# A change to a kernel

A Trainium2 kernel in Tile for eight cores. Each change is traced through the code before it is run; then its result is given, and at the end why.

## The inputs

From the reference program:

~~~python
kernel_name = 'mk_hybrid_d1_jaxref_r8_80ab53'
~~~

The reference program's inputs, by name, type and shape, before any split over the cores:

~~~text
L0_attn_a_x: bfloat16 [2, 1024, 128]
L0_attn_a_Wq: bfloat16 [128, 128]
L0_attn_a_Wk: bfloat16 [128, 128]
L0_attn_a_Wv: bfloat16 [128, 128]
L0_attn_a_Wo: bfloat16 [128, 128]
L0_attn_b_W_in: bfloat16 [128, 136]
L0_attn_b_b_in: bfloat16 [136]
L0_attn_b_W_g: bfloat16 [136, 8]
L0_attn_b_b_g: bfloat16 [8]
L0_attn_b_W_out: bfloat16 [136, 128]
L0_attn_b_b_out: bfloat16 [128]
L0_ffn_gate_w: bfloat16 [16, 128]
L0_ffn_gate_bias: bfloat16 [16]
L0_ffn_gate_proj: bfloat16 [16, 176, 128]
L0_ffn_up_proj: bfloat16 [16, 176, 128]
L0_ffn_down_proj: bfloat16 [16, 128, 176]
L0_ffn_shared_gate_w: bfloat16 [352, 128]
L0_ffn_shared_up_w: bfloat16 [352, 128]
L0_ffn_shared_down_w: bfloat16 [128, 352]
~~~

## The kernel

This version passes the check below. Parts that the changes do not touch are left out, as marked.

~~~python
import numpy as np
import ml_dtypes
import concourse.bass as bass
from concourse import mybir
from concourse.libnrt import get_dma_mask_from_physical, logical_to_physical_core_id
F32 = mybir.dt.float32
F16 = mybir.dt.float16
BF16 = mybir.dt.bfloat16
ALU = mybir.AluOpType
ACTF = mybir.ActivationFunctionType
NCH = 22
NC2 = 11
NSH = 4
PSH = 88
UEV = (2, 4, 6)
CWP = (1, 2, 4, 5)
STREAM_LAG = 2
def input_shard_spec():
    return {"L0_attn_a_x": ("core_a", None, None)}
def _rope_tab(tok):
    fr = 1.0 / 10000.0 ** (np.arange(0, 8, 2, dtype=np.float64) / 8)
    ang = np.asarray(tok, np.float64)[..., None] * fr
    c, s = np.cos(ang), np.sin(ang)
    tab = np.zeros(ang.shape[:-1] + (16,))
    tab[..., 0:8:2] = c
    tab[..., 1:8:2] = c
    tab[..., 8:16:2] = -s
    tab[..., 9:16:2] = s
    return tab.astype(np.float32)
def _consts():
    p = np.arange(128)
    kv = _rope_tab(p[:, None] * 8 + np.arange(8)[None, :]).reshape(128, 128)
    own = np.zeros((8, 128, 40), np.float32)
    for r in range(8):
        q = r % 4
        own[r, :, 0:16] = _rope_tab(q * 128 + p)
        own[r, :, 16:32] = _rope_tab(512 + q * 128 + p)
        own[r, :, 32 + r] = 1.0
    ident = np.eye(128)
    cen = np.eye(128) - 1.0 / 128
    head = p // 8
# ... lines 42 to 47 left out
def kernel(tc, ins, outs):
# ... lines 49 to 54 left out
    with (
# ... lines 56 to 58 left out
        tc.sbuf_pool(name="wk", bufs=2) as wk,
        tc.psum_pool(name="pw", bufs=4) as pw,
        tc.psum_pool(name="pm", bufs=2) as pm,
        tc.psum_pool(name="py", bufs=2) as py,
    ):
        V, S, G, T = nc.vector, nc.scalar, nc.gpsimd, nc.tensor
        def ps_w(shape, dt=F32):
            return pw.tile(shape, dt, name="w", tag="w")
        def ps_m(shape, dt=F32):
            return pm.tile(shape, dt, name="m", tag="m")
        def ps_y(shape, dt=F32):
            return py.tile(shape, dt, name="y", tag="y")
        out_s = sb.tile([128, 8, 2, 128], BF16, name="out_s")
        ex_a = sb.tile([8, 8, 2], F32, name="ex_a")
        ex_b = sb.tile([8, 8, 2], F32, name="ex_b")
        S.preload_act_table_set("sqrt_and_others")
        pid = nc.sync.partition_id()
        r4 = pid % 4
        def load(q, shape, src, nm, dt=BF16):
            t = sb.tile(shape, dt, name=nm)
            q.dma_start(out=t[:], in_=src)
            return t
        w3 = sb.tile([128, 3, 128], BF16, name="w3")
# ... lines 82 to 86 left out
        sg_n = load(nc.scalar, [PSH, NSH, 128], ins["L0_ffn_shared_gate_w"].rearrange("(p c) h -> p c h", c=NSH), "sg_n")
        su_n = load(nc.scalar, [PSH, NSH, 128], ins["L0_ffn_shared_up_w"].rearrange("(p c) h -> p c h", c=NSH), "su_n")
        xo = load(nc.sync, [128, 2, 128], x[0].rearrange("(s t) h -> t s h", s=2)[bass.ds(r4 * 128, 128)], "xo")
        own = load(nc.sync, [128, 40], own_d[bass.ds(pid * 128, 128), :], "own", F32)
        wo = load(nc.gpsimd, [128, 128], ins["L0_attn_a_Wo"][:, :], "wo")
        gw = load(nc.gpsimd, [16, 128], ins["L0_ffn_gate_w"][:, :], "gw")
        gbias = load(nc.gpsimd, [128, 16], ins["L0_ffn_gate_bias"][:].partition_broadcast(128), "gbias")
        gt_n = sb.tile([128, 2, NC2, 128], BF16, name="gt_n")
        up_n = sb.tile([128, 2, NC2, 128], BF16, name="up_n")
        dn_n = sb.tile([128, 2, 8, 176], BF16, name="dn_n")
# ... lines 97 to 106 left out
        win = load(nc.gpsimd, [128, 136], ins["L0_attn_b_W_in"][:, :], "win")
        wg = load(nc.gpsimd, [128, 8], ins["L0_attn_b_W_g"][0:128, :], "wg")
        wg8 = load(nc.gpsimd, [8, 8], ins["L0_attn_b_W_g"][128:136, :], "wg8")
        wout = load(nc.gpsimd, [128, 128], ins["L0_attn_b_W_out"][0:128, :], "wout")
        wout8 = load(nc.gpsimd, [8, 128], ins["L0_attn_b_W_out"][128:136, :], "wout8")
        bin_c = load(nc.gpsimd, [128, 1], ins["L0_attn_b_b_in"][0:128].unsqueeze(1), "bin_c")
        bin8 = load(nc.gpsimd, [8, 1], ins["L0_attn_b_b_in"][128:136].unsqueeze(1), "bin8")
        bg8 = load(nc.gpsimd, [8, 1], ins["L0_attn_b_b_g"][:].unsqueeze(1), "bg8")
        bout = load(nc.gpsimd, [1, 128], ins["L0_attn_b_b_out"][:].unsqueeze(0), "bout")
        cb = pack[:, 0:208].bitcast(BF16)
        tkv = pack[:, 208:336].rearrange("p (n c) -> p n c", n=8)
        ident = cb[:, 0:128]
        cen = cb[:, 128:256]
        m128 = cb[:, 256:384]
        m16 = cb[:, 384:400]
        tb = cb[:, 400:416]
        G.memset(out_s[:], 0.0)
        V.memset(ex_a[:], 0.0)
        V.memset(ex_b[:], 0.0)
        ET = mybir.EngineType
        with (
            tc.collective(
                replica_groups=[list(range(8))], sems=4, shared_outs=[out_s[:], ex_a[:], ex_b[:]]
            ) as cc,
            tc.manual_schedule(engines={ET.PE, ET.DVE, ET.Activation, ET.Pool}),
        ):
            mhalf = sb.tile([128, 1], F32, name="mhalf")
            V.memset(mhalf[:], -0.5)
            eps5 = sb.tile([128, 1], F32, name="eps5")
            V.memset(eps5[:], 1e-5)
            ones1 = sb.tile([1, 128], F16, name="ones1")
            V.memset(ones1[:], 1.0)
            zer = sb.tile([8, 128], F32, name="zer")
            V.memset(zer[:], 0.0)
            s5 = [sb.tile([8, 2, 5], F32, name="s5a"), sb.tile([8, 2, 5], F32, name="s5b")]
            V.memset(s5[0][:], 0.0)
            g8 = [sb.tile([128, 2, 8], F32, name=f"g8_{i}") for i in range(3)]
            for t in g8:
                V.memset(t[:], -1e30)
            vo = sb.tile([128, 8, 129], F16, name="vo")
            V.memset(vo[:, :, 128:129], 1.0)
            xT = sb.tile([128, 8, 128], BF16, name="xT")
# ... lines 149 to 151 left out
            ident16 = sb.tile([128, 128], F16, name="ident16")
            S.copy(out=ident16[:], in_=ident)
            ident32 = sb.tile([128, 128], F32, name="ident32")
# ... lines 155 to 159 left out
            wkv = sb.tile([128, 3, 128], F16, name="wkv")
            wq = sb.tile([128, 2, 128], F16, name="wq")
            S.copy(out=wkv[:, 1, 0::2], in_=pwc[:, 1, 1::2])
            S.copy(out=wkv[:, 1, 1::2], in_=pwc[:, 1, 0::2])
            def stats(src, n, nm):
                st = sb.tile([128, n, 6], F32, name="st" + nm)
                for i in range(n):
                    V.bn_stats(out=st[:, i, :], in_=src[:, i, :])
                d = sb.tile([128, n], F32, name="d" + nm)
                V.tensor_tensor(d[:], st[:, :, 1], st[:, :, 4], ALU.subtract)
                V.scalar_tensor_tensor(out=d[:], in0=d[:], scalar=0.25, in1=d[:], op0=ALU.mult, op1=ALU.mult)
                m = sb.tile([128, n], F32, name="m2" + nm)
                V.tensor_tensor(m[:], st[:, :, 2], st[:, :, 5], ALU.add)
                V.scalar_tensor_tensor(out=d[:], in0=m[:], scalar=1.0 / 128, in1=d[:], op0=ALU.mult, op1=ALU.add)
                rs = sb.tile([128, n], F32, name="rs" + nm)
# ... lines 175 to 180 left out
            tkr = sb.tile([128, 8, 16], F32, name="tkr")
            V.tensor_tensor(tkr[:], tkv, rskv[:].unsqueeze(2).to_broadcast([128, 8, 16]), ALU.mult)
            gT = sb.tile([128, NCH + NSH, 128], BF16, name="gT")
            uT = sb.tile([128, NCH + NSH, 128], BF16, name="uT")
            dT = sb.tile([128, NCH + NSH, 128], BF16, name="dT")
            def evac(dst, src, e):
                if e is S:
                    S.copy(out=dst, in_=src)
                else:
                    V.tensor_copy(out=dst, in_=src)
            def tr_block(dst, src, a, c0, c1, e):
                pt = ps_w([128, 8, 128], BF16)
                for c in range(c0, c1):
                    T.transpose(pt[:, c - c0, :], src[:, c, :], ident)
                evac(dst[:, a * NC2 + c0 : a * NC2 + c1, :], pt[:, 0 : c1 - c0, :], e)
            k16 = sb.tile([128, 8, 128], F16, name="k16")
            vk = ps_y([128, 129])
            def kv_mm(n):
                pk = ps_w([128, 3, 128])
                T.matmul(pk[:].rearrange("p a b -> p (a b)"), lhsT=xT[:, n, :], rhs=wkv[:].rearrange("p a b -> p (a b)"), start=True, stop=True)
                return pk
            t12 = [sb.tile([128, 4, 2, 128], F16, name=f"t12_{h}") for h in range(2)]
            ks = [sb.tile([128, 4, 128], F16, name=f"ks_{h}") for h in range(2)]
            def kv_ev(n, pk):
                V.tensor_tensor(
                    t12[n // 4][:, n % 4, :, :].rearrange("p a (h e) -> p a h e", e=8),
                    pk[:, 0:2, :].rearrange("p a (h e) -> p a h e", e=8),
                    tkr[:, n, :].rearrange("p (a e) -> p a e", a=2).unsqueeze(2).to_broadcast([128, 2, 16, 8]),
                    ALU.mult,
                )
                S.activation(vo[:, n, 0:128], pk[:, 2, :], ACTF.Copy, scale=rskv[:, n : n + 1])
            xoT = sb.tile([128, 2, 128], BF16, name="xoT")
# ... lines 213 to 226 left out
            for n in range(4):
                T.matmul(vk[:], lhsT=k16[:, n, :], rhs=vo[:, n, :], start=(n == 0), stop=False)
# ... lines 229 to 231 left out
            for n in range(4, 8):
                T.matmul(vk[:], lhsT=k16[:, n, :], rhs=vo[:, n, :], start=False, stop=(n == 7))
            V.reciprocal(rso[:], rso[:])
            tor = sb.tile([128, 2, 16], F32, name="tor")
# ... lines 236 to 239 left out
            q12 = sb.tile([128, 2, 2, 128], F16, name="q12")
# ... lines 241 to 250 left out
            qs = sb.tile([128, 2, 128], F16, name="qs")
            V.tensor_tensor(qs[:], q12[:, :, 0, :], q12[:, :, 1, :], ALU.add)
            V.tensor_scalar(qs[:], qs[:], 0.0, None, ALU.max)
            m16s = sb.tile([128, 144], F16, name="m16s")
# ... lines 255 to 266 left out
            qT = sb.tile([128, 2, 128], F16, name="qT")
# ... lines 268 to 272 left out
            den = sb.tile([128, 2, 16], F32, name="den")
            V.tensor_scalar(den[:], pn[:, :, 128:144], 1e-6 / 1024, None, ALU.add)
            V.reciprocal(den[:], den[:])
            at = sb.tile([128, 2, 128], F16, name="at")
# ... lines 277 to 285 left out
            atT = sb.tile([128, 2, 128], F16, name="atT")
# ... lines 287 to 291 left out
            x1 = sb.tile([128, 2, 128], F32, name="x1")
            V.tensor_tensor(x1[:], pa[:], xo[:], ALU.add)
            gwT = sb.tile([128, 16], F32, name="gwT")
            b2 = sb.tile([128, 16], F32, name="b2")
            def gate_weights():
                pg = ps_m([128, 16], BF16)
                T.transpose(pg[:], gw[:], ident[0:16, 0:16])
                V.tensor_copy(out=gwT[:], in_=pg[:])
                V.tensor_scalar(b2[:], gbias[:], 0.5, None, ALU.add)
            wfold = sb.tile([128, 136], F16, name="wfold")
            hb = sb.tile([8, 1], F32, name="hb")
            bs32 = sb.tile([8, 1], F32, name="bs32")
            bo = sb.tile([1, 128], F16, name="bo")
            def fold_recur():
                pwi = ps_m([128, 136], BF16)
                T.transpose(pwi[:, 0:128], win[:, 0:128], ident)
                winT = sb.tile([128, 128], BF16, name="winT")
                S.copy(out=winT[:], in_=pwi[:, 0:128])
                yield
                pwi8 = ps_m([8, 128], BF16)
                T.transpose(pwi8[:], win[:, 128:136], ident)
                winT8 = sb.tile([8, 128], BF16, name="winT8")
                S.copy(out=winT8[:], in_=pwi8[:])
                yield
                pf = ps_m([128, 128 + 8])
                T.matmul(pf[:, 0:128], lhsT=winT[:], rhs=wout[:], start=True, stop=True)
                T.matmul(pf[:, 128:136], lhsT=winT[:], rhs=wg[:], start=True, stop=False)
                T.matmul(pf[:, 128:136], lhsT=winT8[:], rhs=wg8[:], start=False, stop=True)
                S.copy(out=wfold[:], in_=pf[:])
                yield
                pb = ps_m([8, 136])
                T.matmul(pb[0:8, 0:1], lhsT=wg[:], rhs=bin_c[:], start=True, stop=False)
                T.matmul(pb[0:8, 0:1], lhsT=wg8[:], rhs=bin8[:], start=False, stop=True)
                T.matmul(pb[0:1, 8:136], lhsT=bin_c[:], rhs=wout[:], start=True, stop=True)
                yield
                V.tensor_tensor(hb[:], pb[0:8, 0:1], bg8[:], ALU.add)
                V.tensor_tensor(bo[:], pb[0:1, 8:136], bout[:], ALU.add)
                G.tensor_scalar(hb[:], hb[:], 0.5, None, ALU.mult)
                G.tensor_copy(out=bs32[:], in_=bin8[:])
                yield
            def layernorm(src, dst, n):
                st = wk.tile([128, 2, 6], F32, name="lst", tag="lst")
                mv = wk.tile([128, 2, 2], F32, name="lmv", tag="lmv")
                ve = wk.tile([128, 2], F32, name="lve", tag="lve")
                for i in range(n):
                    V.bn_stats(out=st[:, i, :], in_=src[:, i, :])
                for i in range(n):
                    V.bn_aggr(out=mv[:, i, :], in_=st[:, i, :])
                V.tensor_scalar(ve[:, 0:n], mv[:, 0:n, 1], 1e-5, None, ALU.add)
                G.tensor_tensor(ve[:, 0:n], ve[:, 0:n], mhalf[:].to_broadcast([128, n]), ALU.pow)
                yield
                for i in range(n):
                    V.tensor_scalar(dst[:, i, :], src[:, i, :], mv[:, i, 0:1], ve[:, i : i + 1], ALU.subtract, ALU.mult)
                yield
            def prep(xin, n, gi, H):
                g8t = g8[gi]
                xn = wk.tile([128, 2, 128], F32, name="xn", tag="xn")
                yield from layernorm(xin, xn, n)
                pt = ps_m([128, n, 128])
                for i in range(n):
                    T.transpose(pt[:, i, :], xn[:, i, :], ident32[:])
                xh = wk.tile([128, n, 128], F16, name="xh", tag=f"xh{n}")
                S.copy(out=xh[:], in_=pt[:])
                xf = wk.tile([128, n, 128], F32, name="xf", tag=f"xf{n}")
                V.tensor_copy(out=xf[:], in_=pt[:])
                for i in range(n):
                    H[i]["xh"] = xh[:, i, :]
                yield
                pl = ps_m([128, n, 16])
                for i in range(n):
                    T.matmul(pl[:, i, :], lhsT=xf[:, i, :], rhs=gwT[:], start=True, stop=True)
                t = wk.tile([128, 2, 16], F32, name="t", tag="t")
                S.activation(t[:, 0:n, :], pl[:], ACTF.Tanh, scale=0.5)
                yield
                sf = wk.tile([128, 2, 16], F32, name="sf", tag="sf")
                V.scalar_tensor_tensor(out=sf[:, 0:n, :], in0=t[:, 0:n, :], scalar=0.5, in1=b2[:].unsqueeze(1).to_broadcast([128, n, 16]), op0=ALU.mult, op1=ALU.add)
                s1 = wk.tile([128, 2, 16], F32, name="s1", tag="s1")
                G.tensor_scalar(s1[:, 0:n, :], t[:, 0:n, :], 1.0, None, ALU.add)
                prs = sf[:, 0:n, :].rearrange("p s (g b) -> p (s g) b", b=2)
                hi = wk.tile([128, 2, 4, 2], F32, name="hi", tag="hi")
                hif = hi[:, 0:n].rearrange("p s g a -> p (s g a)")
                V.tensor_tensor(hif, prs[:, :, 0], prs[:, :, 1], ALU.max)
                pp = wk.tile([128, 2, 4, 2], F32, name="pp", tag="pp")
                ppf = pp[:, 0:n].rearrange("p s g a -> p (s g a)")
                V.tensor_tensor(ppf, prs[:, :, 0], prs[:, :, 1], ALU.add)
                pmx = wk.tile([128, 2, 4], F32, name="pmx", tag="pmx")
                V.tensor_tensor(pmx[:, 0:n], pp[:, 0:n, :, 0], pp[:, 0:n, :, 1], ALU.max)
                hs = wk.tile([128, 2, 4], F32, name="hs", tag="hs")
# ... lines 380 to 382 left out
                v8 = wk.tile([128, 2, 8], F32, name="v8", tag="v8")
                for i in range(n):
                    V.max(out=v8[:, i, :], in_=g8t[:, i, :])
                tm = wk.tile([128, 2, 16], F32, name="tm", tag="tm")
# ... lines 387 to 395 left out
                v8b = wk.tile([128, 2, 8], F32, name="v8b", tag="v8b")
                for i in range(n):
                    V.max(out=v8b[:, i, :], in_=tm[:, i, :])
                sm = wk.tile([128, 2], F32, name="sm", tag="sm")
# ... lines 400 to 406 left out
                cwx = wk.tile([128, 2, 16, 16], F16, name="cwx", tag="cwx")
# ... lines 408 to 414 left out
                cwb = wk.tile([128, n, 2, 128], F16, name="cwb", tag=f"cwb{n}")
# ... lines 416 to 419 left out
            GROUPS = [(NCH, NCH + NSH, PSH)]
            GROUPS += [(a * NC2 + c, a * NC2 + min(c + 4, NC2), 128) for a in range(2) for c in range(0, NC2, 4)]
            def head(h, gi):
# ... lines 423 to 431 left out
                sg = wk.tile([128, 4, 128], F16, name="sg", tag="sg", bufs=4)
                S.activation(sg[0:P, 0:n, :], pg[0:P, 0:n, :], ACTF.Silu)
                ac = wk.tile([128, 4, 128], F16, name="ac", tag="ac", bufs=10)
                if gi in UEV:
                    u16 = wk.tile([128, 4, 128], F16, name="u16", tag="u16", bufs=3)
# ... lines 437 to 441 left out
            def weight(h, gi, ac):
                if gi == 0:
                    return
                c0, c1, P = GROUPS[gi]
                E = G if gi in CWP else V
                cwa = h["cwb"][:, c0 // NC2, :]
                E.tensor_tensor(ac[:, 0 : c1 - c0, :], ac[:, 0 : c1 - c0, :], cwa.unsqueeze(1).to_broadcast([128, c1 - c0, 128]), ALU.mult)
            def tail(h, gi, ac):
                c0, c1, P = GROUPS[gi]
                if gi == 0:
                    h["y"] = ps_y([128, 128])
                for c in range(c0, c1):
                    T.matmul(
                        h["y"][:], lhsT=ac[0:P, c - c0, :], rhs=dT[0:P, c, :],
                        start=(gi == 0 and c == c0), stop=(gi == len(GROUPS) - 1 and c == c1 - 1),
                    )
            sides = []
            def advance(k=1):
                for _ in range(k):
                    for g in list(sides):
                        try:
                            next(g)
                        except StopIteration:
                            sides.remove(g)
            def run_ffn(H, done, k, extra=None):
                todo = [(h, gi) for h in range(len(H)) for gi in range(len(GROUPS))]
                wait_w, wait_t = [], []
                step = 0
                while todo or wait_w or wait_t:
                    if extra:
                        extra(step)
                    ready_t = [e for e in wait_t if e[0] <= step]
                    if todo:
                        h, gi = todo[0]
                        while "xh" not in H[h]:
                            advance()
                        todo.pop(0)
                        ac = head(H[h], gi)
                        wait_w.append((h, gi, ac))
                    if not todo:
                        while wait_w and "cwb" not in H[wait_w[0][0]]:
                            advance()
                    keep = 1 if todo else 0
                    m = 0
                    while len(wait_w) > keep and m < 3 and (wait_w[0][1] == 0 or "cwb" in H[wait_w[0][0]]):
                        h, gi, ac = wait_w.pop(0)
                        weight(H[h], gi, ac)
                        wait_t.append((step + 1, h, gi, ac))
                        m += 1
                    for e in ready_t:
                        wait_t.remove(e)
                        _, h, gi, ac = e
                        tail(H[h], gi, ac)
                        if gi == len(GROUPS) - 1:
                            done(h)
                    advance(k)
                    step += 1
            LP = [None, None]
            x1p = [None, None]
            x2 = [None, None]
            def recur(y, i):
                xin = sb.tile([128, 1, 128], F32, name=f"x1p_{i}")
                x1p[i] = xin
                V.tensor_tensor(xin[:, 0, :], y[:], x1[:, i, :], ALU.add)
                xn = wk.tile([128, 1, 128], F16, name="xnb", tag="xnb")
                yield from layernorm(xin, xn, 1)
                pt = ps_m([128, 128], F16)
                T.transpose(pt[:], xn[:, 0, :], ident16[:])
                xnT = wk.tile([128, 128], F16, name="xnT", tag="xnT")
                S.copy(out=xnT[:], in_=pt[:])
                yield
                pz = ps_m([8, 2, 128])
                T.matmul(pz[:, 0, :], lhsT=wfold[:, 128:136], rhs=xnT[:], start=True, stop=True)
                T.matmul(pz[:, 1, :], lhsT=win[:, 128:136], rhs=xnT[:], start=True, stop=True)
                tg = wk.tile([8, 128], F32, name="tg", tag="tg")
                S.activation(tg[:], pz[:, 0, :], ACTF.Tanh, bias=hb[:], scale=0.5)
                yield
                g = wk.tile([8, 128], F32, name="g", tag="g")
                V.tensor_scalar(g[:], tg[:], 0.5, 0.5, ALU.mult, ALU.add)
                og = wk.tile([8, 128], F32, name="og", tag="og")
                V.tensor_scalar(og[:], tg[:], -0.5, 0.5, ALU.mult, ALU.add)
                V.scalar_tensor_tensor(out=og[:], in0=pz[:, 1, :], scalar=bs32[:], in1=og[:], op0=ALU.add, op1=ALU.mult)
                lp = wk.tile([8, 128, 2], F32, name="lp", tag="lp")
                V.tensor_tensor_scan(out=lp[:, :, 0], data0=g[:], data1=zer[:], initial=1.0, op0=ALU.mult, op1=ALU.add)
                V.tensor_tensor_scan(out=lp[:, :, 1], data0=g[:], data1=og[:], initial=0.0, op0=ALU.mult, op1=ALU.add)
                LP[i] = lp
                yield
                ex = (ex_a, ex_b)[i]
                inc = cc.remote_dma_broadcast_einops(ex[:], lp[:, 127, :], remote_sem=cc.sems[i], repeat="R p f -> S p R f")
                cc.wait_inc(cc.sems[i], inc, acquire=[ex[:]])
                for _ in range(EXW[i]):
                    yield
                s = s5[i]
                if i == 1:
                    G.tensor_copy(out=s[:, :, 0], in_=s5[0][:, :, 4])
                for b in range(2):
                    V.tensor_tensor_scan(
                        out=s[:, b, 1:5], data0=ex[:, 4 * b : 4 * b + 4, 0], data1=ex[:, 4 * b : 4 * b + 4, 1],
                        initial=0.0 if i == 0 else s[:, b, 0:1], op0=ALU.mult, op1=ALU.add,
                    )
                si = wk.tile([8, 1], F32, name="si", tag="si")
                jk = wk.tile([8, 2, 4], F32, name="jk", tag="jk")
                V.scalar_tensor_tensor(
                    out=jk[:], in0=s[:, :, 0:4], scalar=1.0,
                    in1=own[0:8, 32:40].rearrange("p (a b) -> p a b", a=2),
                    op0=ALU.mult, op1=ALU.mult, accum_out=si[:],
                )
                stt = wk.tile([8, 128], F16, name="stt", tag="stt")
                V.scalar_tensor_tensor(out=stt[:], in0=lp[:, :, 0], scalar=si[:], in1=lp[:, :, 1], op0=ALU.mult, op1=ALU.add)
                po = ps_m([128, 128])
                T.matmul(po[:], lhsT=xnT[:], rhs=wfold[:, 0:128], start=True, stop=False)
                T.matmul(po[:], lhsT=ones1[:], rhs=bo[:], start=False, stop=False)
                T.matmul(po[:], lhsT=stt[:], rhs=wout8[:], start=False, stop=True)
                yield
                t = sb.tile([128, 1, 128], F32, name=f"x2_{i}")
                V.tensor_tensor(t[:, 0, :], po[:], xin[:, 0, :], ALU.add)
                x2[i] = t
                yield from prep(t, 1, 1 + i, [H2[i]])
            o16 = [None, None]
            def send(i):
                for arm in tc.SwitchCoreId([mybir.EngineType.Pool]):
                    rank = arm.logical % 8
                    base = arm.logical - rank
                    phys = logical_to_physical_core_id(base, arm.node_id_4)
                    mask = get_dma_mask_from_physical(int(arm) % 128, phys)
                    cc.remote_dma(
                        out_s[:, rank, i, :], o16[i][:], remote_sem=cc.sems[2 + i],
                        pid=phys % 8, routing_id=arm.pa.rid, dma_engine_mask=mask,
                    )
                    if rank == 0:
                        tot = 0
                        for rr in range(8):
                            p2 = logical_to_physical_core_id(base + rr, arm.node_id_4)
                            tot += bin(get_dma_mask_from_physical(p2, phys)).count("1")
                        cc.wait_inc(cc.sems[2 + i], tot, acquire=[out_s[:, :, i, :]])
                for b in range(2):
                    (nc.sync if b == 0 else nc.scalar).dma_start(
                        out=out[b, i * 512 : (i + 1) * 512, :].rearrange("(r p) h -> p r h", p=128),
                        in_=out_s[:, 4 * b : 4 * b + 4, i, :],
                    )
            H1 = [{}, {}]
            H2 = [{}, {}]
            EXW = (4, 4)
            P1 = prep(x1, 2, 0, H1)
            next(P1)
            gate_weights()
            tr_block(uT, up_n[:, 0], 0, 6, NC2, S)
# ... lines 589 to 591 left out
            def more_weights(step):
# ... lines 593 to 608 left out
                if step == 7:
                    tr_block(dT, dnv[1], 1, 6, NC2, V)
                    sides.append(fold_recur())
            def done1(h):
                sides.append(recur(H1[h]["y"], h))
            def done2(h):
                o16[h] = sb.tile([128, 128], BF16, name=f"o16_{h}")
                V.tensor_tensor(o16[h][:], H2[h]["y"][:], x2[h][:, 0, :], ALU.add)
                send(h)
            run_ffn(H1, done1, 2, more_weights)
            run_ffn(H2, done2, 2)
~~~

## The check

Each version is built for the chip and then run in the instruction-level simulator with its race detector on. The run must end, and the outputs must be finite and agree with the reference within bounds. A version can fail by a data race, a semaphore race, a deadlock, NaN or inf, wrong values, a read of memory that it has not written, or a refusal by the build. The simulator fills memory that was never written with NaN and refuses most reads of bytes that still belong to an earlier tile. Tile gives a tile its slot at its first write; tiles of one tag take their slots in the order in which the code first writes them, while other ready work may be reordered; a deadlock over slots is found when the kernel is built. The race detector takes semaphore waits and drains, with what follows from them, as order. Queue order serves between TensorE's matmuls and transposes, except in the row-tile case below; on another engine it does not order a compute instruction's write after an earlier compute instruction's read, whatever the distance. It also counts as data races, when nothing orders them, two engines on one PSUM bank and 32-partition quadrant, reads included; two matmuls from different row tiles of one tiling mode into one bank and quadrant; and two Pool instructions in which different Q7 cores both read or both write the same 16 partitions, the cores being counted from each operand's start partition. A wait on an engine's compute instruction covers its earlier compute instructions. Most reads of SBUF or PSUM bytes last written under another tensor's name are refused, padding included.

## Change 1, to the kernel above

~~~diff
--- before.py
+++ after.py
@@ -33,8 +33,8 @@
     own = np.zeros((8, 128, 40), np.float32)
     for r in range(8):
         q = r % 4
-        own[r, :, 0:16] = _rope_tab(q * 128 + p)
-        own[r, :, 16:32] = _rope_tab(512 + q * 128 + p)
+        own[r, :, 0:16] = _rope_tab(q * 256 + p)
+        own[r, :, 16:32] = _rope_tab(q * 256 + 128 + p)
         own[r, :, 32 + r] = 1.0
     ident = np.eye(128)
     cen = np.eye(128) - 1.0 / 128
@@ -59,7 +59,8 @@
         tc.sbuf_pool(name="wk", bufs=2) as wk,
         tc.psum_pool(name="pw", bufs=4) as pw,
         tc.psum_pool(name="pm", bufs=2) as pm,
-        tc.psum_pool(name="py", bufs=2) as py,
+        tc.psum_pool(name="py", bufs=1) as py,
+        tc.psum_pool(name="pd", bufs=1) as pd,
     ):
         V, S, G, T = nc.vector, nc.scalar, nc.gpsimd, nc.tensor
         def ps_w(shape, dt=F32):
@@ -69,8 +70,7 @@
         def ps_y(shape, dt=F32):
             return py.tile(shape, dt, name="y", tag="y")
         out_s = sb.tile([128, 8, 2, 128], BF16, name="out_s")
-        ex_a = sb.tile([8, 8, 2], F32, name="ex_a")
-        ex_b = sb.tile([8, 8, 2], F32, name="ex_b")
+        ex = sb.tile([8, 8, 2], F32, name="ex")
         S.preload_act_table_set("sqrt_and_others")
         pid = nc.sync.partition_id()
         r4 = pid % 4
@@ -86,7 +86,7 @@
         nc.sync.dma_start(out=w3[:, 0, :], in_=ins["L0_attn_a_Wq"][:, :])
         sg_n = load(nc.scalar, [PSH, NSH, 128], ins["L0_ffn_shared_gate_w"].rearrange("(p c) h -> p c h", c=NSH), "sg_n")
         su_n = load(nc.scalar, [PSH, NSH, 128], ins["L0_ffn_shared_up_w"].rearrange("(p c) h -> p c h", c=NSH), "su_n")
-        xo = load(nc.sync, [128, 2, 128], x[0].rearrange("(s t) h -> t s h", s=2)[bass.ds(r4 * 128, 128)], "xo")
+        xo = load(nc.sync, [128, 2, 128], x[0, bass.ds(r4 * 256, 256), :].rearrange("(s t) h -> t s h", s=2), "xo")
         own = load(nc.sync, [128, 40], own_d[bass.ds(pid * 128, 128), :], "own", F32)
         wo = load(nc.gpsimd, [128, 128], ins["L0_attn_a_Wo"][:, :], "wo")
         gw = load(nc.gpsimd, [16, 128], ins["L0_ffn_gate_w"][:, :], "gw")
@@ -111,8 +111,10 @@
         wout8 = load(nc.gpsimd, [8, 128], ins["L0_attn_b_W_out"][128:136, :], "wout8")
         bin_c = load(nc.gpsimd, [128, 1], ins["L0_attn_b_b_in"][0:128].unsqueeze(1), "bin_c")
         bin8 = load(nc.gpsimd, [8, 1], ins["L0_attn_b_b_in"][128:136].unsqueeze(1), "bin8")
-        bg8 = load(nc.gpsimd, [8, 1], ins["L0_attn_b_b_g"][:].unsqueeze(1), "bg8")
-        bout = load(nc.gpsimd, [1, 128], ins["L0_attn_b_b_out"][:].unsqueeze(0), "bout")
+        bro = sb.tile([128, 144], BF16, name="bro")
+        nc.gpsimd.dma_start(out=bro[:, 0:128], in_=ins["L0_attn_b_b_out"][:].partition_broadcast(128))
+        nc.gpsimd.dma_start(out=bro[:, 128:136], in_=ins["L0_attn_b_b_g"][:].partition_broadcast(128))
+        nc.gpsimd.dma_start(out=bro[:, 136:144], in_=ins["L0_attn_b_b_in"][128:136].partition_broadcast(128))
         cb = pack[:, 0:208].bitcast(BF16)
         tkv = pack[:, 208:336].rearrange("p (n c) -> p n c", n=8)
         ident = cb[:, 0:128]
@@ -121,12 +123,11 @@
         m16 = cb[:, 384:400]
         tb = cb[:, 400:416]
         G.memset(out_s[:], 0.0)
-        V.memset(ex_a[:], 0.0)
-        V.memset(ex_b[:], 0.0)
+        V.memset(ex[:], 0.0)
         ET = mybir.EngineType
         with (
             tc.collective(
-                replica_groups=[list(range(8))], sems=4, shared_outs=[out_s[:], ex_a[:], ex_b[:]]
+                replica_groups=[list(range(8))], sems=3, shared_outs=[out_s[:], ex[:]]
             ) as cc,
             tc.manual_schedule(engines={ET.PE, ET.DVE, ET.Activation, ET.Pool}),
         ):
@@ -134,13 +135,18 @@
             V.memset(mhalf[:], -0.5)
             eps5 = sb.tile([128, 1], F32, name="eps5")
             V.memset(eps5[:], 1e-5)
-            ones1 = sb.tile([1, 128], F16, name="ones1")
-            V.memset(ones1[:], 1.0)
             zer = sb.tile([8, 128], F32, name="zer")
             V.memset(zer[:], 0.0)
-            s5 = [sb.tile([8, 2, 5], F32, name="s5a"), sb.tile([8, 2, 5], F32, name="s5b")]
-            V.memset(s5[0][:], 0.0)
-            g8 = [sb.tile([128, 2, 8], F32, name=f"g8_{i}") for i in range(3)]
+            s5 = sb.tile([8, 2, 5], F32, name="s5")
+            V.memset(s5[:], 0.0)
+            wz = sb.tile([128, 512], BF16, name="wz")
+            V.memset(wz[:], 0.0)
+            pdt = pd.tile([128, 512], F32, name="pdt")
+            def warm(k):
+                for _ in range(k):
+                    T.matmul(pdt[:], lhsT=wz[:, 0:128], rhs=wz[:], start=True, stop=True)
+            warm(8)
+            g8 = [sb.tile([128, 2, 8], F32, name=f"g8_{i}") for i in range(2)]
             for t in g8:
                 V.memset(t[:], -1e30)
             vo = sb.tile([128, 8, 129], F16, name="vo")
@@ -194,7 +200,7 @@
                     T.transpose(pt[:, c - c0, :], src[:, c, :], ident)
                 evac(dst[:, a * NC2 + c0 : a * NC2 + c1, :], pt[:, 0 : c1 - c0, :], e)
             k16 = sb.tile([128, 8, 128], F16, name="k16")
-            vk = ps_y([128, 129])
+            vk = ps_y([128, 2, 256])[:, 0, 0:129]
             def kv_mm(n):
                 pk = ps_w([128, 3, 128])
                 T.matmul(pk[:].rearrange("p a b -> p (a b)"), lhsT=xT[:, n, :], rhs=wkv[:].rearrange("p a b -> p (a b)"), start=True, stop=True)
@@ -225,12 +231,12 @@
             for n in range(4, 8):
                 kv_ev(n, kv_mm(n))
             for n in range(4):
-                T.matmul(vk[:], lhsT=k16[:, n, :], rhs=vo[:, n, :], start=(n == 0), stop=False)
+                T.matmul(vk, lhsT=k16[:, n, :], rhs=vo[:, n, :], start=(n == 0), stop=False)
             S.preload_act_table_set("silu_and_others")
             V.tensor_tensor(ks[1][:], t12[1][:, :, 0, :], t12[1][:, :, 1, :], ALU.add)
             V.tensor_scalar(k16[:, 4:8, :], ks[1][:], 0.0, None, ALU.max)
             for n in range(4, 8):
-                T.matmul(vk[:], lhsT=k16[:, n, :], rhs=vo[:, n, :], start=False, stop=(n == 7))
+                T.matmul(vk, lhsT=k16[:, n, :], rhs=vo[:, n, :], start=False, stop=(n == 7))
             V.reciprocal(rso[:], rso[:])
             tor = sb.tile([128, 2, 16], F32, name="tor")
             V.tensor_tensor(
@@ -296,72 +302,81 @@
             def gate_weights():
                 pg = ps_m([128, 16], BF16)
                 T.transpose(pg[:], gw[:], ident[0:16, 0:16])
-                V.tensor_copy(out=gwT[:], in_=pg[:])
-                V.tensor_scalar(b2[:], gbias[:], 0.5, None, ALU.add)
-            wfold = sb.tile([128, 136], F16, name="wfold")
-            hb = sb.tile([8, 1], F32, name="hb")
-            bs32 = sb.tile([8, 1], F32, name="bs32")
-            bo = sb.tile([1, 128], F16, name="bo")
+                gwt = sb.tile([128, 16], BF16, name="gwt")
+                S.copy(out=gwt[:], in_=pg[:])
+                pg = ps_m([128, 16])
+                T.matmul(pg[:], lhsT=cen, rhs=gwt[:], start=True, stop=True)
+                S.copy(out=gwT[:], in_=pg[:])
+                G.tensor_scalar(b2[:], gbias[:], 0.5, None, ALU.add)
+            wfold = sb.tile([128, 144], F16, name="wfold")
+            brow = sb.tile([128, 144], F32, name="brow")
             def fold_recur():
-                pwi = ps_m([128, 136], BF16)
-                T.transpose(pwi[:, 0:128], win[:, 0:128], ident)
-                winT = sb.tile([128, 128], BF16, name="winT")
-                S.copy(out=winT[:], in_=pwi[:, 0:128])
-                yield
-                pwi8 = ps_m([8, 128], BF16)
-                T.transpose(pwi8[:], win[:, 128:136], ident)
-                winT8 = sb.tile([8, 128], BF16, name="winT8")
-                S.copy(out=winT8[:], in_=pwi8[:])
-                yield
-                pf = ps_m([128, 128 + 8])
+                pwi = ps_m([128, 2, 128])
+                T.matmul(pwi[:, 0, :], lhsT=win[:, 0:128], rhs=cen, start=True, stop=True)
+                T.matmul(pwi[0:8, 1, :], lhsT=win[:, 128:136], rhs=cen, start=True, stop=True)
+                winT = sb.tile([128, 128], F16, name="winT")
+                S.copy(out=winT[:], in_=pwi[:, 0, :])
+                winT8 = sb.tile([8, 128], F16, name="winT8")
+                S.copy(out=winT8[:], in_=pwi[0:8, 1, :])
+                binx = sb.tile([128, 128], BF16, name="binx")
+                G.tensor_copy(out=binx[:], in_=bin_c[:].to_broadcast([128, 128]))
+                binx8 = sb.tile([8, 128], BF16, name="binx8")
+                G.tensor_copy(out=binx8[:], in_=bin8[:].to_broadcast([8, 128]))
+                yield
+                pf = ps_m([128, 144])
                 T.matmul(pf[:, 0:128], lhsT=winT[:], rhs=wout[:], start=True, stop=True)
                 T.matmul(pf[:, 128:136], lhsT=winT[:], rhs=wg[:], start=True, stop=False)
                 T.matmul(pf[:, 128:136], lhsT=winT8[:], rhs=wg8[:], start=False, stop=True)
+                T.matmul(pf[:, 136:144], lhsT=cen, rhs=win[:, 128:136], start=True, stop=True)
                 S.copy(out=wfold[:], in_=pf[:])
                 yield
-                pb = ps_m([8, 136])
-                T.matmul(pb[0:8, 0:1], lhsT=wg[:], rhs=bin_c[:], start=True, stop=False)
-                T.matmul(pb[0:8, 0:1], lhsT=wg8[:], rhs=bin8[:], start=False, stop=True)
-                T.matmul(pb[0:1, 8:136], lhsT=bin_c[:], rhs=wout[:], start=True, stop=True)
-                yield
-                V.tensor_tensor(hb[:], pb[0:8, 0:1], bg8[:], ALU.add)
-                V.tensor_tensor(bo[:], pb[0:1, 8:136], bout[:], ALU.add)
-                G.tensor_scalar(hb[:], hb[:], 0.5, None, ALU.mult)
-                G.tensor_copy(out=bs32[:], in_=bin8[:])
-                yield
-            def layernorm(src, dst, n):
-                st = wk.tile([128, 2, 6], F32, name="lst", tag="lst")
+                pb = ps_m([128, 136])
+                T.matmul(pb[:, 0:128], lhsT=binx[:], rhs=wout[:], start=True, stop=True)
+                T.matmul(pb[:, 128:136], lhsT=binx[:], rhs=wg[:], start=True, stop=False)
+                T.matmul(pb[:, 128:136], lhsT=binx8[:], rhs=wg8[:], start=False, stop=True)
+                V.tensor_tensor(brow[:, 0:136], pb[:], bro[:, 0:136], ALU.add)
+                G.tensor_copy(out=brow[:, 136:144], in_=bro[:, 136:144])
+                yield
+            def rstd(src, i, mv, rs):
+                st = wk.tile([128, 6], F32, name="lst", tag="lst", bufs=4)
+                V.bn_stats(out=st[:], in_=src)
+                V.bn_aggr(out=mv[:, i, :], in_=st[:])
+            def prep(xin, H, gi, nw):
+                n = 2
+                g8t = g8[gi]
                 mv = wk.tile([128, 2, 2], F32, name="lmv", tag="lmv")
                 ve = wk.tile([128, 2], F32, name="lve", tag="lve")
                 for i in range(n):
-                    V.bn_stats(out=st[:, i, :], in_=src[:, i, :])
-                for i in range(n):
-                    V.bn_aggr(out=mv[:, i, :], in_=st[:, i, :])
-                V.tensor_scalar(ve[:, 0:n], mv[:, 0:n, 1], 1e-5, None, ALU.add)
-                G.tensor_tensor(ve[:, 0:n], ve[:, 0:n], mhalf[:].to_broadcast([128, n]), ALU.pow)
-                yield
-                for i in range(n):
-                    V.tensor_scalar(dst[:, i, :], src[:, i, :], mv[:, i, 0:1], ve[:, i : i + 1], ALU.subtract, ALU.mult)
-                yield
-            def prep(xin, n, gi, H):
-                g8t = g8[gi]
-                xn = wk.tile([128, 2, 128], F32, name="xn", tag="xn")
-                yield from layernorm(xin, xn, n)
+                    rstd(xin[:, i, :], i, mv, ve)
+                V.tensor_scalar(ve[:], mv[:, :, 1], 1e-5, None, ALU.add)
+                G.tensor_tensor(ve[:], ve[:], mhalf[:].to_broadcast([128, n]), ALU.pow)
                 pt = ps_m([128, n, 128])
                 for i in range(n):
-                    T.transpose(pt[:, i, :], xn[:, i, :], ident32[:])
-                xh = wk.tile([128, n, 128], F16, name="xh", tag=f"xh{n}")
-                S.copy(out=xh[:], in_=pt[:])
-                xf = wk.tile([128, n, 128], F32, name="xf", tag=f"xf{n}")
-                V.tensor_copy(out=xf[:], in_=pt[:])
-                for i in range(n):
+                    T.transpose(pt[:, i, :], xin[:, i, :], ident32[:])
+                xf = wk.tile([128, n, 128], F32, name="xf", tag="xf")
+                S.copy(out=xf[:], in_=pt[:])
+                warm(nw)
+                yield
+                pl = ps_m([128, n, 16])
+                for i in range(n):
+                    T.matmul(pl[:, i, :], lhsT=xf[:, i, :], rhs=gwT[:], start=True, stop=True)
+                warm(nw)
+                xn = wk.tile([128, 2, 128], F16, name="xn", tag="xn")
+                for i in range(n):
+                    V.tensor_scalar(xn[:, i, :], xin[:, i, :], mv[:, i, 0:1], ve[:, i : i + 1], ALU.subtract, ALU.mult)
+                hr = wk.tile([128, 2], F32, name="hr", tag="hr")
+                V.tensor_scalar(hr[:], ve[:], 0.5, None, ALU.mult)
+                pt = ps_m([128, n, 128], F16)
+                for i in range(n):
+                    T.transpose(pt[:, i, :], xn[:, i, :], ident16[:])
+                xh = wk.tile([128, n, 128], F16, name="xh", tag="xh")
+                for i in range(n):
+                    S.copy(out=xh[:, i, :], in_=pt[:, i, :])
                     H[i]["xh"] = xh[:, i, :]
                 yield
-                pl = ps_m([128, n, 16])
-                for i in range(n):
-                    T.matmul(pl[:, i, :], lhsT=xf[:, i, :], rhs=gwT[:], start=True, stop=True)
                 t = wk.tile([128, 2, 16], F32, name="t", tag="t")
-                S.activation(t[:, 0:n, :], pl[:], ACTF.Tanh, scale=0.5)
+                for i in range(n):
+                    S.activation(t[:, i, :], pl[:, i, :], ACTF.Tanh, scale=hr[:, i : i + 1])
                 yield
                 sf = wk.tile([128, 2, 16], F32, name="sf", tag="sf")
                 V.scalar_tensor_tensor(out=sf[:, 0:n, :], in0=t[:, 0:n, :], scalar=0.5, in1=b2[:].unsqueeze(1).to_broadcast([128, n, 16]), op0=ALU.mult, op1=ALU.add)
@@ -446,13 +461,14 @@
                 E = G if gi in CWP else V
                 cwa = h["cwb"][:, c0 // NC2, :]
                 E.tensor_tensor(ac[:, 0 : c1 - c0, :], ac[:, 0 : c1 - c0, :], cwa.unsqueeze(1).to_broadcast([128, c1 - c0, 128]), ALU.mult)
+            ybank = {}
             def tail(h, gi, ac):
                 c0, c1, P = GROUPS[gi]
                 if gi == 0:
-                    h["y"] = ps_y([128, 128])
+                    h["y"] = ybank["y"][:, h["i"], 0:128]
                 for c in range(c0, c1):
                     T.matmul(
-                        h["y"][:], lhsT=ac[0:P, c - c0, :], rhs=dT[0:P, c, :],
+                        h["y"], lhsT=ac[0:P, c - c0, :], rhs=dT[0:P, c, :],
                         start=(gi == 0 and c == c0), stop=(gi == len(GROUPS) - 1 and c == c1 - 1),
                     )
             sides = []
@@ -496,67 +512,78 @@
                             done(h)
                     advance(k)
                     step += 1
-            LP = [None, None]
-            x1p = [None, None]
-            x2 = [None, None]
-            def recur(y, i):
-                xin = sb.tile([128, 1, 128], F32, name=f"x1p_{i}")
-                x1p[i] = xin
-                V.tensor_tensor(xin[:, 0, :], y[:], x1[:, i, :], ALU.add)
-                xn = wk.tile([128, 1, 128], F16, name="xnb", tag="xnb")
-                yield from layernorm(xin, xn, 1)
-                pt = ps_m([128, 128], F16)
-                T.transpose(pt[:], xn[:, 0, :], ident16[:])
-                xnT = wk.tile([128, 128], F16, name="xnT", tag="xnT")
-                S.copy(out=xnT[:], in_=pt[:])
-                yield
-                pz = ps_m([8, 2, 128])
-                T.matmul(pz[:, 0, :], lhsT=wfold[:, 128:136], rhs=xnT[:], start=True, stop=True)
-                T.matmul(pz[:, 1, :], lhsT=win[:, 128:136], rhs=xnT[:], start=True, stop=True)
-                tg = wk.tile([8, 128], F32, name="tg", tag="tg")
-                S.activation(tg[:], pz[:, 0, :], ACTF.Tanh, bias=hb[:], scale=0.5)
-                yield
+            x1p = sb.tile([128, 2, 128], F32, name="x1p")
+            x2b = sb.tile([128, 2, 128], F32, name="x2b")
+            x2 = sb.tile([128, 2, 128], F32, name="x2")
+            lp = sb.tile([8, 256, 2], F32, name="lp")
+            def recur(y, i, nw):
+                V.tensor_tensor(x1p[:, i, :], y, x1[:, i, :], ALU.add)
+                mv = wk.tile([128, 1, 2], F32, name="rmv", tag="rmv")
+                ve = wk.tile([128, 1], F32, name="rve", tag="rve")
+                rstd(x1p[:, i, :], 0, mv, ve)
+                V.tensor_scalar(ve[:], mv[:, :, 1], 1e-5, None, ALU.add)
+                G.tensor_tensor(ve[:], ve[:], mhalf[:], ALU.pow)
+                xb_ = wk.tile([128, 128], F32, name="xpb", tag="xpb")
+                G.tensor_tensor(xb_[:], x1p[:, i, :], brow[:, 0:128], ALU.add)
+                pt = ps_m([128, 128])
+                T.transpose(pt[:], x1p[:, i, :], ident32[:])
+                xr = wk.tile([128, 128], F16, name="xr", tag="xr")
+                S.copy(out=xr[:], in_=pt[:])
+                warm(nw)
+                yield
+                pz = ps_m([128, 144])
+                T.matmul(pz[:], lhsT=xr[:], rhs=wfold[:], start=True, stop=True)
+                warm(nw)
+                z = wk.tile([128, 16], F32, name="z", tag="z")
+                V.scalar_tensor_tensor(out=z[:], in0=pz[:, 128:144], scalar=ve[:], in1=brow[:, 128:144], op0=ALU.mult, op1=ALU.add)
+                yield
+                tg = wk.tile([128, 8], F32, name="tg", tag="tg")
+                S.activation(tg[:], z[:, 0:8], ACTF.Tanh, scale=0.5)
+                V.scalar_tensor_tensor(out=x2b[:, i, :], in0=pz[:, 0:128], scalar=ve[:], in1=xb_[:], op0=ALU.mult, op1=ALU.add)
+                yield
+                gb = wk.tile([128, 2, 8], F32, name="gb", tag="gb")
+                V.tensor_scalar(gb[:, 0, :], tg[:], 0.5, 0.5, ALU.mult, ALU.add)
+                V.tensor_scalar(gb[:, 1, :], tg[:], -0.5, 0.5, ALU.mult, ALU.add)
+                V.tensor_tensor(gb[:, 1, :], gb[:, 1, :], z[:, 8:16], ALU.mult)
+                pt = ps_m([8, 2, 128])
+                for j in range(2):
+                    T.transpose(pt[:, j, :], gb[:, j, :], ident32[:])
+                warm(nw)
                 g = wk.tile([8, 128], F32, name="g", tag="g")
-                V.tensor_scalar(g[:], tg[:], 0.5, 0.5, ALU.mult, ALU.add)
-                og = wk.tile([8, 128], F32, name="og", tag="og")
-                V.tensor_scalar(og[:], tg[:], -0.5, 0.5, ALU.mult, ALU.add)
-                V.scalar_tensor_tensor(out=og[:], in0=pz[:, 1, :], scalar=bs32[:], in1=og[:], op0=ALU.add, op1=ALU.mult)
-                lp = wk.tile([8, 128, 2], F32, name="lp", tag="lp")
-                V.tensor_tensor_scan(out=lp[:, :, 0], data0=g[:], data1=zer[:], initial=1.0, op0=ALU.mult, op1=ALU.add)
-                V.tensor_tensor_scan(out=lp[:, :, 1], data0=g[:], data1=og[:], initial=0.0, op0=ALU.mult, op1=ALU.add)
-                LP[i] = lp
-                yield
-                ex = (ex_a, ex_b)[i]
-                inc = cc.remote_dma_broadcast_einops(ex[:], lp[:, 127, :], remote_sem=cc.sems[i], repeat="R p f -> S p R f")
-                cc.wait_inc(cc.sems[i], inc, acquire=[ex[:]])
-                for _ in range(EXW[i]):
-                    yield
-                s = s5[i]
-                if i == 1:
-                    G.tensor_copy(out=s[:, :, 0], in_=s5[0][:, :, 4])
+                S.copy(out=g[:], in_=pt[:, 0, :])
+                yield
+                t0 = 128 * i
+                V.tensor_tensor_scan(
+                    out=lp[:, t0 : t0 + 128, 0], data0=g[:], data1=zer[:],
+                    initial=1.0 if i == 0 else lp[:, 127, 0:1], op0=ALU.mult, op1=ALU.add,
+                )
+                V.tensor_tensor_scan(
+                    out=lp[:, t0 : t0 + 128, 1], data0=g[:], data1=pt[:, 1, :],
+                    initial=0.0 if i == 0 else lp[:, 127, 1:2], op0=ALU.mult, op1=ALU.add,
+                )
+                yield
+            def exchange():
+                inc = cc.remote_dma_broadcast_einops(ex[:], lp[:, 255, :], remote_sem=cc.sems[0], repeat="R p f -> S p R f")
+                cc.wait_inc(cc.sems[0], inc, acquire=[ex[:]])
                 for b in range(2):
                     V.tensor_tensor_scan(
-                        out=s[:, b, 1:5], data0=ex[:, 4 * b : 4 * b + 4, 0], data1=ex[:, 4 * b : 4 * b + 4, 1],
-                        initial=0.0 if i == 0 else s[:, b, 0:1], op0=ALU.mult, op1=ALU.add,
+                        out=s5[:, b, 1:5], data0=ex[:, 4 * b : 4 * b + 4, 0], data1=ex[:, 4 * b : 4 * b + 4, 1],
+                        initial=0.0, op0=ALU.mult, op1=ALU.add,
                     )
                 si = wk.tile([8, 1], F32, name="si", tag="si")
                 jk = wk.tile([8, 2, 4], F32, name="jk", tag="jk")
                 V.scalar_tensor_tensor(
-                    out=jk[:], in0=s[:, :, 0:4], scalar=1.0,
+                    out=jk[:], in0=s5[:, :, 0:4], scalar=1.0,
                     in1=own[0:8, 32:40].rearrange("p (a b) -> p a b", a=2),
                     op0=ALU.mult, op1=ALU.mult, accum_out=si[:],
                 )
-                stt = wk.tile([8, 128], F16, name="stt", tag="stt")
+                stt = wk.tile([8, 256], F16, name="stt", tag="stt")
                 V.scalar_tensor_tensor(out=stt[:], in0=lp[:, :, 0], scalar=si[:], in1=lp[:, :, 1], op0=ALU.mult, op1=ALU.add)
-                po = ps_m([128, 128])
-                T.matmul(po[:], lhsT=xnT[:], rhs=wfold[:, 0:128], start=True, stop=False)
-                T.matmul(po[:], lhsT=ones1[:], rhs=bo[:], start=False, stop=False)
-                T.matmul(po[:], lhsT=stt[:], rhs=wout8[:], start=False, stop=True)
-                yield
-                t = sb.tile([128, 1, 128], F32, name=f"x2_{i}")
-                V.tensor_tensor(t[:, 0, :], po[:], xin[:, 0, :], ALU.add)
-                x2[i] = t
-                yield from prep(t, 1, 1 + i, [H2[i]])
+                pst = ps_m([128, 2, 128])
+                warm(4)
+                for i in range(2):
+                    T.matmul(pst[:, i, :], lhsT=stt[:, 128 * i : 128 * i + 128], rhs=wout8[:], start=True, stop=True)
+                V.tensor_tensor(x2[:], pst[:], x2b[:], ALU.add)
             o16 = [None, None]
             def send(i):
                 for arm in tc.SwitchCoreId([mybir.EngineType.Pool]):
@@ -565,7 +592,7 @@
                     phys = logical_to_physical_core_id(base, arm.node_id_4)
                     mask = get_dma_mask_from_physical(int(arm) % 128, phys)
                     cc.remote_dma(
-                        out_s[:, rank, i, :], o16[i][:], remote_sem=cc.sems[2 + i],
+                        out_s[:, rank, i, :], o16[i][:], remote_sem=cc.sems[1 + i],
                         pid=phys % 8, routing_id=arm.pa.rid, dma_engine_mask=mask,
                     )
                     if rank == 0:
@@ -573,18 +600,17 @@
                         for rr in range(8):
                             p2 = logical_to_physical_core_id(base + rr, arm.node_id_4)
                             tot += bin(get_dma_mask_from_physical(p2, phys)).count("1")
-                        cc.wait_inc(cc.sems[2 + i], tot, acquire=[out_s[:, :, i, :]])
+                        cc.wait_inc(cc.sems[1 + i], tot, acquire=[out_s[:, :, i, :]])
                 for b in range(2):
                     (nc.sync if b == 0 else nc.scalar).dma_start(
-                        out=out[b, i * 512 : (i + 1) * 512, :].rearrange("(r p) h -> p r h", p=128),
+                        out=out[b].rearrange("(r s p) h -> s p r h", s=2, p=128)[i],
                         in_=out_s[:, 4 * b : 4 * b + 4, i, :],
                     )
-            H1 = [{}, {}]
-            H2 = [{}, {}]
-            EXW = (4, 4)
-            P1 = prep(x1, 2, 0, H1)
+            H1 = [{"i": 0}, {"i": 1}]
+            H2 = [{"i": 0}, {"i": 1}]
+            gate_weights()
+            P1 = prep(x1, H1, 0, 0)
             next(P1)
-            gate_weights()
             tr_block(uT, up_n[:, 0], 0, 6, NC2, S)
             sides.append(P1)
             sdv = sd_n[:].rearrange("h (p c) -> h c p", c=NSH)
@@ -610,10 +636,21 @@
                     tr_block(dT, dnv[1], 1, 6, NC2, V)
                     sides.append(fold_recur())
             def done1(h):
-                sides.append(recur(H1[h]["y"], h))
+                R = recur(H1[h]["y"], h, 2 * h)
+                if h == 0:
+                    sides.append(R)
+                else:
+                    for _ in R:
+                        pass
             def done2(h):
                 o16[h] = sb.tile([128, 128], BF16, name=f"o16_{h}")
-                V.tensor_tensor(o16[h][:], H2[h]["y"][:], x2[h][:, 0, :], ALU.add)
+                V.tensor_tensor(o16[h][:], H2[h]["y"], x2[:, h, :], ALU.add)
                 send(h)
-            run_ffn(H1, done1, 2, more_weights)
-            run_ffn(H2, done2, 2)
+            ybank["y"] = ps_y([128, 2, 256])
+            run_ffn(H1, done1, 1, more_weights)
+            advance(20)
+            exchange()
+            P2 = prep(x2, H2, 1, 2)
+            sides.append(P2)
+            ybank["y"] = ps_y([128, 2, 256])
+            run_ffn(H2, done2, 1)
~~~

### Trace

1. The hunks, in the diff's order.
- `own` rows and the `xo` slice: core q holds tokens q·256..q·256+255.
- PSUM pools: `py` goes to one buffer and `pd` is new with one.
- `ex_a` and `ex_b` become one `ex`; `sems` goes from 4 to 3.
- `bg8` and `bout` give way to `bro` [128,144].
- `ones1` goes; `wz`, `pdt` and `warm` arrive; `s5` is one tile; `g8` has two entries.
- `vk` becomes a slice of a one-bank `py` tile.
- `gate_weights` and `fold_recur` are rewritten; `brow` [128,144] and a wider `wfold` are new.
- `prep` is reordered; `layernorm` is replaced by `rstd`.
- `tail` writes halves of `ybank["y"]`.
- `recur` is rewritten and `exchange` is new.
- `send` uses `cc.sems[1 + i]`; the output rearrange changes.
- The drivers use k = 1, `done1` drains h = 1 in place, and `advance(20)` precedes `exchange()`.

2. Token layout. Rank r holds rows r·256 + s·128 + p. The output view `"(r s p) h -> s p r h"` with s=2, p=128 covers 4·2·128 = 1024 rows in that order, and indexed by `[i]` it matches `out_s[:, 4*b:4*b+4, i, :]`. The rope rows `q * 256 + p` and `q * 256 + 128 + p` agree with it. Consistent.

3. PSUM space. Buffers are 4 + 2 + 1 + 1 = 8. A [128,2,256] F32 tile is 2048 bytes per partition, one bank, and `pdt` is 512·4 = 2048 bytes. Eight banks exist, so they fit exactly.

4. Do the two halves of `ybank["y"]` break accumulation? A start matmul clears the written bits of the whole bank on the quadrants written, as the Trainium skill's PSUM page states. h = 1's start would spoil h = 0 only while h = 0's group is open. `todo` lists all seven groups of h = 0 first, `wait_w` is popped from the front and `wait_t` is served in order, so `tail(h0, 6)` precedes `tail(h1, 0)`. Matmuls complete in program order. The clear touches bits and leaves data. The Vector read of half 0 against h = 1's matmuls shares a bank within one tensor, which Tile serializes. No loss here.

5. `py` with one buffer. The second y tile is first written by `tail(H2[0], 0)`. The readers of the first are the two `V.tensor_tensor(x1p[:, i, :], y, ...)`, both issued before `exchange()`. Its slot is free by then. Any further `ps_y` use between `vk` and the first y would be in left-out lines.

6. Semaphores. `exchange` uses index 0 and `send` uses 1 and 2, which with `sems=3` are all distinct. `ex` is zeroed before the collective and broadcast into once, with `wait_inc(..., acquire=[ex[:]])` before the scans. There is no second use of one semaphore.

7. `prep` and the two `pm` slots. The order is `pt`, `pl`, second `pt`, then a Tanh reading `pl` in the next segment. Could another `ps_m` come between? At step 0, `while "xh" not in H[h]: advance()` runs segment 2, and the closing `advance(k)` runs segment 3. `fold_recur` joins only at step 7, so it does not interpose there.

8. Who writes `brow` before its first read? The only writer is the third segment of `fold_recur`: `V.tensor_tensor(brow[:, 0:136], pb[:], bro[:, 0:136], ALU.add)`, with a Pool copy for columns 136:144. The segments are: first, `winT`; second, `wfold`; third, `brow`. The first reader is in the first segment of `recur`: `G.tensor_tensor(xb_[:], x1p[:, i, :], brow[:, 0:128], ALU.add)`. The step numbers decide.

9. The loop by hand with k = 1. `GROUPS` has 1 + 2·3 = 7 entries, so step s heads (h0, s) for s = 0..6, and step 7 heads (h1, 0). With `keep = 1`, step 1 pops gi 0 into `wait_t` with ready step 2. If `cwb` is present in time, step s weights gi s−1; step 7 weights gi 6 and appends ready step 8. At step 8, `ready_t` holds (h0, 6), so `tail` and then `done1(0)` run, appending `recur`.

The sides: `extra(7)` appends `fold_recur` at the top of step 7. `advance(1)` ending step 7 runs its first segment. `advance(1)` ending step 8 sees `[..., fold_recur, recur]`: `fold_recur`'s second segment writes `wfold`, then `recur`'s first segment reads `brow`. The third segment runs only at the end of step 9. The read is therefore traced one step before the write.

10. Can late `cwb` move this? The yields inside `prep` after `sf` are partly left out. With `cwb` first seen at step a, up to three groups are weighted per step. For a = 6, step 6 pops gi 1, 2, 3; step 7 has gi 4, 5, 6 plus (h1, 0) and pops 4, 5, 6. The tail of gi 6 is still at step 8. Only a ≥ 7 moves `done1(0)` to step 9, where `fold_recur`'s third segment would run just before `recur`'s first. With segment 3 at the end of step 0 and segment 4 at the end of step 1, a ≥ 7 needs at least five hidden yields before `cwb` is set. There are five gaps after `sf`, the last directly after the `cwb` tile is made. That is possible but looks like many.

11. Could the old schedule have hidden this? It used k = 2: by the first advance of step 8 `fold_recur` was on its third segment, and the old `recur` read `hb` only in its second segment and `bo` after the exchange. The new code halves the advances and moves a bias read into the first segment. No extra `advance()` runs between steps 7 and 8, since `xh` exists for both halves and `todo` is not empty.

12. Does any dependency repair the order? Tile derives dependencies from the traced order, so the earlier `brow` read becomes a read before a write, and the later write waits for it. `brow` has no memset and no other writer. The other early reads hold: `wfold` is written at step 8 and read in `recur`'s second segment at step 9. `brow[:, 128:144]` is read at step 9 after the third segment, which stands first in `sides`.

13. Remaining places, briefly. `pz` live across two `recur` segments and the scan's PSUM `data1` beside SBUF `data0` are one PSUM input each on Vector. Pool's new operands, `bin_c`, `brow` and `x1p` among them, are SBUF. `g8[1]` exists for P2. Nothing earlier than step 8 fails in the printed lines.

14. Weighing. The one fault found is `xb_` reading `brow[:, 0:128]` for h = 0 before `fold_recur` has written it. It holds for any `prep` with at most four hidden yields before `cwb`. The expected first failure is a read of memory never written; its NaN would otherwise flow through `x2b` into the output. The remaining doubt is the hidden yield count.

Verdict before the run: it reads memory that it has not written, or goes out of bounds (chance of passing: 21 in 100).

### Result

The version read memory that it had not written, or went out of bounds.

~~~text
concourse.bass_interp.WorkerFailure: Worker process crashed during simulation: 1 (exit code 1), 2 (exit code 1), 3 (exit code 1), 4 (exit code 1), 5 (exit code 1), 6 (exit code 1), 7 (exit code 1), 8 (exit code 1)
Worker 1 raised RuntimeError: Attempt to read data for sbuf tensor brow_392 (id: 73) accessed memory that's uninitialized
(The other workers' errors are in this exception's `raised`, and on stderr.)
~~~

## Trying a fix

Steps 8 and 9 found this fault: the sbuf tensor `brow_392` in worker 1's message is `brow`, which `xb_` reads in the first segment of `recur` at step 8, before the third segment of `fold_recur` writes it at step 9. That early read must follow the write.

~~~diff
--- before.py
+++ after.py
@@ -524,6 +524,4 @@
                 V.tensor_scalar(ve[:], mv[:, :, 1], 1e-5, None, ALU.add)
                 G.tensor_tensor(ve[:], ve[:], mhalf[:], ALU.pow)
-                xb_ = wk.tile([128, 128], F32, name="xpb", tag="xpb")
-                G.tensor_tensor(xb_[:], x1p[:, i, :], brow[:, 0:128], ALU.add)
                 pt = ps_m([128, 128])
                 T.transpose(pt[:], x1p[:, i, :], ident32[:])
@@ -537,4 +535,6 @@
                 z = wk.tile([128, 16], F32, name="z", tag="z")
                 V.scalar_tensor_tensor(out=z[:], in0=pz[:, 128:144], scalar=ve[:], in1=brow[:, 128:144], op0=ALU.mult, op1=ALU.add)
+                xb_ = wk.tile([128, 128], F32, name="xpb", tag="xpb")
+                G.tensor_tensor(xb_[:], x1p[:, i, :], brow[:, 0:128], ALU.add)
                 yield
                 tg = wk.tile([128, 8], F32, name="tg", tag="tg")
~~~

At the end of step 9, `fold_recur` stands before `recur` in `sides`, so `brow` is complete when the second segment of `recur` reads either part of it. `xb_` is still ready before `x2b` in the third segment. No tile, semaphore or PSUM bank is added. What remains is a fault after step 8 that the crash hid, such as wrong values from the folded centering or the single exchange; the printed arithmetic of both agrees. Chance of passing: 79 in 100.

The patched version passed the check.

The pass confirms that the move puts every read of `brow` after its writes, and that the first fault hid no later one that the check can find; the patched version was not run on a chip. The patch cures the fault. It gives up only the place of the `xb_` add beside the statistics. Its margin is thin: the last fold segment and the second segment of `recur` share one advance, and their order in `sides` decides.

## Why change 1 failed

The rule is that dependencies follow the traced order: a read traced first can only make the later write wait for it. It comes from Tile's access tracking. Before the change, the bias reads stood in later segments of `recur`, which ran after the fold had written `hb` and `bo`. A chip would be harmed too, since by the code the bias is added from bytes not yet written.

The trace in hindsight. The forecast was right. Steps 8 and 9 decided it, and a recount agrees with both. Steps 9 and 10 leaned on the left-out part of `prep`, the number of yields before `cwb`; the first result settles that doubt. One detail of step 11 is false: the old `recur` read `hb` in its fourth segment, not its second, since `yield from layernorm` yields twice and the `xnT` segment once before the Tanh. A read in the second segment would have come too early: the old fold wrote `hb` in its fifth segment, in the first advance of step 9, and `recur`, appended at step 8 at the earliest, reached its fourth segment no sooner than the second advance of step 9. The conclusion of step 11 stands, that the old schedule kept these reads after their writes. The pass of the patched version bears out that the early read for `xb_` was the one fault.

To carry over. When a change alters how often side generators are advanced, or moves a read into an earlier segment, recount by loop step which segment writes each shared tile and which first reads it.
